# A change to a kernel

A Trainium2 kernel in Tile for eight cores. Each change is traced through the code before it is run; then its result is given, and at the end why.

## The inputs

From the reference program:

~~~python
kernel_name = 'mk_recurrent_d1_jaxref_r4_0cc78c'
_drawn_inputs = setup_float32
def setup_float32(seed: int=0):
    np.random.seed(seed)
    _w = jnp.asarray
    def _L0_attn_setup():
        import jax, jax.numpy as jnp
        import numpy as np
        B, S, D = (2, 512, 1024)
        NH, NKV = (32, 8)
        HD = D // NH
        NREP = NH // NKV
        SCALE = HD ** (-0.5)
        key = jax.random.key(0)
        kx, kq, kk, kv, ko = jax.random.split(key, 5)
        s = 0.02
        return {'x': jax.random.normal(kx, (B, S, D), dtype=jnp.float32), 'wq': jax.random.normal(kq, (D, NH * HD), dtype=jnp.float32) * s, 'wk': jax.random.normal(kk, (D, NKV * HD), dtype=jnp.float32) * s, 'wv': jax.random.normal(kv, (D, NKV * HD), dtype=jnp.float32) * s, 'wo': jax.random.normal(ko, (NH * HD, D), dtype=jnp.float32) * s}
    _L0_attn_in = _L0_attn_setup()
    def _L0_ffn_setup():
        import jax, jax.numpy as jnp
        import numpy as np
        B, S, D, O, E, R = (2, 1024, 1024, 1024, 8, 16)
        TOP_K = 2
        SCALING = 32.0 / 16.0
        key = jax.random.key(0)
        k = jax.random.split(key, 6)
        x = jax.random.normal(k[0], (B, S, D), dtype=jnp.float32)
        W_base = jax.random.normal(k[1], (O, D), dtype=jnp.float32) * 0.02
        b_base = jax.random.normal(k[2], (O,), dtype=jnp.float32) * 0.02
        W_router = jax.random.normal(k[3], (E, D), dtype=jnp.float32) * 0.01
        lora_A = jax.random.normal(k[4], (E, R, D), dtype=jnp.float32) * (1.0 / np.sqrt(D))
        lora_B = jax.random.normal(k[5], (E, O, R), dtype=jnp.float32) * 0.02
        return {'x': x, 'W_base': W_base, 'b_base': b_base, 'W_router': W_router, 'lora_A': lora_A, 'lora_B': lora_B}
    _L0_ffn_in = _L0_ffn_setup()
    _d = {'L0_attn_x': _L0_attn_in['x'], 'L0_attn_wq': _L0_attn_in['wq'], 'L0_attn_wk': _L0_attn_in['wk'], 'L0_attn_wv': _L0_attn_in['wv'], 'L0_attn_wo': _L0_attn_in['wo'], 'L0_ffn_W_base': _L0_ffn_in['W_base'], 'L0_ffn_b_base': _L0_ffn_in['b_base'], 'L0_ffn_W_router': _L0_ffn_in['W_router'], 'L0_ffn_lora_A': _L0_ffn_in['lora_A'], 'L0_ffn_lora_B': _L0_ffn_in['lora_B']}
    _x0 = _d['L0_attn_x']
    _d['L0_attn_x'] = jax.random.normal(jax.random.fold_in(jax.random.key(0), 1), (2, 2048, 1024), dtype=_x0.dtype)
    del _x0
    return _d
def setup_float32(seed=0):
    import zlib
    import numpy as np
    out = dict(_drawn_inputs(seed))
    spreads = {}
    factors = {'L0_attn_wq': 8.0,
     'L0_attn_wk': 8.0,
     'L0_attn_wv': 3.862,
     'L0_attn_wo': 3.914,
     'L0_ffn_W_base': 4.694,
     'L0_ffn_b_base': 25.433,
     'L0_ffn_W_router': 8.0,
     'L0_ffn_lora_A': 8.0,
     'L0_ffn_lora_B': 8.0}
    for name, (base, spread) in spreads.items():
        noise = np.random.default_rng([zlib.crc32(name.encode()), seed]).standard_normal(out[name].shape)
        drawn = base * np.exp(spread * noise) if base else spread * noise
        out[name] = jnp.asarray(drawn.astype(out[name].dtype))
    for name, factor in factors.items():
        out[name] = (out[name] * factor).astype(out[name].dtype)
    return out
def setup_inputs():
    return {k: jnp.asarray(v).astype(jnp.bfloat16) for k, v in setup_float32(0).items()}
~~~

## The kernel

This version passes the check below. Parts that the changes do not touch are left out, as marked.

~~~python
import concourse.bass as bass
import concourse.tile as tile
from concourse import mybir
BF = mybir.dt.bfloat16
F32 = mybir.dt.float32
U32 = mybir.dt.uint32
AF = mybir.ActivationFunctionType
ALU = mybir.AluOpType
AX = mybir.AxisListType
ALL = ("core_a", "core_b", "hbm")
GROUP = [list(range(8))]
SCALE = 32.0 ** -0.5
SHIFT = 70.0 / SCALE
NEG = -1.0e30
WARM = 2
LOW = 1.0e-30
LASTPM = 1.001
def input_shard_spec():
    return {
        "L0_attn_wq": (None, ALL),
        "L0_attn_wk": (None, ALL),
        "L0_attn_wv": (None, ALL),
        "L0_ffn_W_base": (ALL, None),
        "L0_ffn_b_base": (ALL,),
        "L0_ffn_lora_B": (None, ALL, None),
    }
def kernel(tc, ins, outs):
# ... lines 28 to 33 left out
    with ExitStack() as es:
        pool = lambda name, bufs: es.enter_context(tc.sbuf_pool(name=name, bufs=bufs))
        cst = pool("cst", 1)
        big = pool("big", 3)
        wk2 = pool("wk2", 2)
        ft = pool("ft", 5)
        sm = pool("sm", 2)
# ... lines 41 to 44 left out
        def T(p, shape, dt, name, tag=None):
            return p.tile(shape, dt, name=name, tag=tag or name)
        E = mybir.EngineType
# ... lines 48 to 50 left out
        def load_x(p):
            if p < 3:
                nc.sync.dma_start(out=xo[p][:], in_=x[bass.ds(row0 + p * 512, 128), :])
            else:
                for b in range(2):
                    nc.sync.dma_start(out=xo[p][64 * b:64 * b + 64, :], in_=x[bass.ds(pid * 64 + 2048 * b + 1536, 64), :])
        def halves_x():
            for b in range(2):
                for n in range(2):
                    nc.sync.dma_start(out=xo[3][64 * n:64 * n + 64, 512 * b:512 * b + 512], in_=x[bass.ds(pid * 64 + 2048 * b + 1536, 64), 512 * n:512 * n + 512])
# ... lines 61 to 65 left out
        nc.sync.dma_start(out=wq[:], in_=ins["L0_attn_wq"][:, :].rearrange("(k p) c -> p k c", p=128))
        wb_in = T(wk2, [128, 1024], BF, "wb_in", tag="yo")
        lb_in = T(cst, [128, 8, 16], BF, "lb_in")
        bcol = T(cst, [128, 1], BF, "bcol")
        la_in = T(wk2, [128, 1024], BF, "la_in", tag="yo")
        wr_in = T(ft, [8, 1024], BF, "wr_in", tag="f")
        def gate_load(t):
            nc.gpsimd.memset(t, 0.0)
        def base_loads():
            gate_load(wb_in[:, 0:1])
            nc.sync.dma_start(out=wb_in[:], in_=ins["L0_ffn_W_base"][:, :])
            nc.sync.dma_start(out=lb_in[:], in_=ins["L0_ffn_lora_B"][:, :, :].rearrange("e o r -> o e r"))
            nc.sync.dma_start(out=bcol[:], in_=ins["L0_ffn_b_base"][:].rearrange("(o a) -> o a", a=1))
        def lora_loads():
            gate_load(xo[2][:, 0:1])
            load_x(2)
            nc.sync.dma_start(out=la_in[:], in_=ins["L0_ffn_lora_A"][:, :, :].flatten_outer_dims())
            nc.sync.dma_start(out=wr_in[:], in_=ins["L0_ffn_W_router"][:, :])
            load_x(3)
        wo = T(cst, [128, 8, 1024], BF, "wo")
        def const(shape, dt, name, fill, *sels, eng=None):
            t = T(cst, shape, dt, name)
            (eng or nc.gpsimd).memset(t[:], fill)
            for pattern, cmp, v, base, cm, rows in sels:
                nc.gpsimd.affine_select(out=t[rows, :], in_=t[rows, :], pattern=pattern, compare_op=cmp, fill=v, base=base, channel_multiplier=cm)
            return t
        def zeros(shape, name, eng):
            t = T(cst, shape, BF, name)
            fl = t[:]
            if len(shape) == 3:
                fl = fl.rearrange("p a b -> p (a b)")
            eng.memset(fl.bitcast(U32), 0)
            return t
# ... lines 99 to 103 left out
        KT = [zeros([128, 4, 128], f"KT{b}", nc.vector) for b in range(2)]
        mbt = [zeros([128, 4, 128], f"mbt{b}", nc.vector) for b in range(2)]
        KA = [T(cst, [128, 2048], BF, f"KA{b}") for b in range(2)]
        for b in range(2):
            nc.gpsimd.memset(KA[b][:].bitcast(U32), 0x3F803F80)
        QA = [[None, None], [None, None]]
        V = [T(cst, [128, 16, 34], BF, f"V{b}") for b in range(2)]
        xT = [T(cst, [128, 9, 128], BF, f"xT{p}") for p in range(4)]
        RS = [T(cst, [128, 2], F32, f"RS{p}") for p in range(4)]
        VAL, VE, STT = {}, {}, {}
        def own_t(p, ks):
            if ks[0] == 0:
                PTR[p] = T(ps_s, [128, 8, 128], BF, "ptr", tag="pS")
            pt = PTR[p]
            for k in ks:
                nc.tensor.transpose(pt[:, k, :], xo[p][:, 128 * k:128 * k + 128], ident[:])
            nc.scalar.copy(xT[p][:, ks[0]:ks[-1] + 1, :], pt[:, ks[0]:ks[-1] + 1, :])
        PTR = {}
        def stat_half(p, h):
            if h == 0:
                STT[p] = T(sm, [128, 2, 6], F32, "st")
            nc.vector.bn_stats(STT[p][:, h, :], xo[p][:, 512 * h:512 * h + 512])
        def stat_pow(p):
            mv = T(sm, [128, 2], F32, "mv")
            nc.vector.bn_aggr(mv[:], STT[p][:])
            vals = T(cst, [128, 3], F32, f"vals{p}")
            ve = T(cst, [128, 1], F32, f"ve{p}")
            nc.vector.tensor_scalar(ve[:], mv[:, 1:2], 1e-5, None, op0=ALU.add)
            nc.gpsimd.tensor_tensor(vals[:, 1:2], ve[:], mhalf[:], op=ALU.pow)
            nc.vector.tensor_copy(vals[:, 0:1], mv[:, 0:1])
            nc.vector.tensor_copy(S9[p][:, 6:7], vals[:, 0:1])
            VAL[p], VE[p] = vals, ve
        def s9_step(p, n):
            vals, s9 = VAL[p], S9[p]
            if n == 0:
                nc.vector.tensor_tensor(vals[:, 2:3], VE[p][:], vals[:, 1:2], op=ALU.mult)
            elif n == 1:
                nc.vector.tensor_copy(s9[:, 0:3], vals[:])
            else:
                nc.vector.tensor_tensor(s9[:, 3:6], vals[:], s9[:, 0:3], op=ALU.subtract)
        def stat_rows(p, early=False):
            pt = T(ps_s, [128, 128], BF, "ptr1", tag="pS") if early else T(ps_m, [128, 128], BF, "ptr1", tag="m")
            nc.tensor.transpose(pt[:], S9[p][:], ident[:])
            return pt
        def stat_copy(p, pt):
            nc.vector.tensor_copy(xT[p][:, 8, :], pt[:])
        def stat_rs(p):
            nc.vector.tensor_copy(RS[p][:, 0:1], VAL[p][:, 1:2])
            nc.vector.tensor_scalar(RS[p][:, 1:2], VAL[p][:, 1:2], 0.5, None, op0=ALU.mult)
        def gather(*pairs, before=None, between=None, middle=None):
            with tc.collective(replica_groups=GROUP, shared_outs=[d[:] for d, _ in pairs], sems=len(pairs)) as cc:
# ... lines 155 to 158 left out
                for n, (dst, src) in enumerate(pairs):
                    incs.append(cc.remote_dma_broadcast_einops(dst[:].rearrange("p r k t -> p r (k t)"), src[:].rearrange("p k t -> p (k t)"), remote_sem=sems[n], repeat="R p f -> S p R f"))
                    if n == 0 and between is not None:
                        between()
                if middle is not None:
                    middle[0]()
                for n, (dst, src) in enumerate(pairs):
                    cc.wait_inc(sems[n], incs[n], acquire=[dst[:]])
                    if n == 0 and middle is not None:
                        middle[1]()
        xall = [T(big, [128, 8, 9, 128], BF, f"xa{p}", tag="big") for p in range(3)]
        C = {}
        w9 = T(cst, [128, 192], BF, "w9")
        wbT = T(cst, [128, 10, 128], BF, "wbT")
        def sum_columns(srcT, n, name):
            o9 = T(cst, [n, 128], BF, name)
            nc.vector.memset(o9[:].bitcast(U32), 0)
            pcs = T(ps_m, [n, 1], F32, "pcs", tag="m")
            for k in range(8):
                nc.tensor.matmul(pcs[:], srcT(k), onesq[:, 0:1], start=(k == 0), stop=(k == 7))
            cs = T(sm, [n, 1], F32, name + "s")
            nc.vector.tensor_scalar(cs[:], pcs[:], -1.0, None, op0=ALU.mult)
            nc.vector.tensor_copy(o9[:, 0:1], cs[:])
            nc.vector.tensor_copy(o9[:, 3:4], cs[:])
            nc.vector.tensor_tensor(o9[:, 6:7], cs[:], o9[:, 0:1], op=ALU.subtract)
            return o9
        def weight_sums():
            pc = T(ps_m, [128, 192], F32, "pc", tag="m")
            for k in range(8):
                nc.tensor.matmul(pc[:, 128:192], onesq[:], wkv[:, k, :], start=(k == 0), stop=(k == 7))
            for k in range(8):
                nc.tensor.matmul(pc[:, 0:128], onesq[:], wq[:, k, :], start=(k == 0), stop=(k == 7))
            return pc
        def weight_rows(pc):
            chi = T(cst, [128, 192], BF, "chi")
            nc.vector.tensor_copy(chi[:], pc[:])
            clo = T(cst, [128, 192], F32, "clo")
            nc.vector.tensor_tensor(clo[:], pc[:], chi[:], op=ALU.subtract)
            nc.vector.tensor_scalar(clo[:], clo[:], C["cB"][:], None, op0=ALU.mult)
            nc.vector.scalar_tensor_tensor(w9[:], chi[:], C["cA"][:], clo[:], op0=ALU.mult, op1=ALU.add)
        wball = T(cst, [128, 8, 10, 128], BF, "wball")
        laT = T(cst, [128, 9, 136], BF, "laT")
        PASS, LAT = 0.263, 0.22
        clk = {"pe": 0.0, "act": 0.0, "dve": 0.0}
        slots = [0.0, 0.0]
        INF = 1.0e9
        owner = [None]
        deferred = []
        def pe(us):
            clk["pe"] += us
        def dve(us, after=None):
            t = max(clk["dve"], clk["pe"] + LAT if after is None else after) + us
            clk["dve"] = t
            return t
        def act(us, after=None):
            t = max(clk["act"], clk["pe"] + LAT if after is None else after) + us
            clk["act"] = t
            return t
        def copy(out_, in_, act_us, dve_us, after=None):
            base = clk["pe"] + LAT if after is None else after
            if max(clk["act"], base) + act_us < max(clk["dve"], base) + dve_us:
                nc.scalar.copy(out_, in_)
                return act(act_us, after)
            nc.vector.tensor_copy(out_, in_)
            return dve(dve_us, after)
        def take():
            i = min((0, 1), key=lambda j: slots[j])
            slots[i] = INF
            return i
        def free(t, i):
            slots[i] = t + LAT
        def close():
            owner[0] = None
        QS, RB, KVS, QT, MT, KVT = {}, {}, {}, {}, {}, {}
        LATE = []
        def tok(p, b, k):
            return xall[p][:, :, k, 64 * b:64 * b + 64] if p == 3 else xall[p][:, 4 * b:4 * b + 4, k, :]
        def project_kv(p, pre=None):
# ... lines 237 to 267 left out
            for k in range(4 if pre is not None else 0, 9):
                for b in range(2):
                    nc.tensor.matmul(pkv[64 * b:64 * b + 64, :], wkv[:, k, :] if k < 8 else w9[:, 128:192], tok(p, b, k), start=(k == 0), stop=(k == 8))
                if k % 3 == 2 and k < 8 and pre is None:
                    yield 3, None, 0
            close()
            kvs = T(wk2, [128, 512], BF, "kvs")
            def spread_kt(b):
                kr = slice(64 * b, 64 * b + 32)
                for g in range(4):
                    nc.vector.tensor_copy(KT[b][32 * g:32 * g + 32, g, :], kvs[kr, 0:128])
                dve(0.4)
            def spread(b):
                kr = slice(64 * b, 64 * b + 32)
                nc.vector.tensor_copy(KA[b][0:32, c], kvs[kr, :])
                nc.vector.tensor_copy(KA[b][64:96, c], kvs[kr, :])
                dve(0.4)
            for b in range(2):
                r = slice(64 * b, 64 * b + 64)
                nc.vector.tensor_tensor(kvs[r, :], pkv[r, :], rb[b][r, :], op=ALU.mult)
                t = dve(0.6)
                if p == 0 and b == 0:
                    spread_kt(0)
            free(t, sl)
# ... lines 292 to 294 left out
            else:
                LATE.extend([lambda: spread(0), lambda: spread_kt(1), lambda: spread(1)])
            KVS[p], KVT[p] = kvs, t
        def project_v(p):
            yield 1, "small", KVT[p]
            sl = take()
            kvs = KVS[p]
            pv = T(ps_m, [128, 4, 4, 32], BF, "pvt", tag="m")
            for j in range(4):
                nc.tensor.transpose(pv[:, j, :, :].rearrange("t a d -> t (a d)"), kvs[:, 128 * j:128 * j + 128], ident[:])
            for bb in range(2):
                nc.vector.tensor_copy(V[bb][:, 4 * p:4 * p + 4, 0:32], pv[:, :, 2 * bb + 1, :])
            free(dve(0.3), sl)
        def project_q(p, b, pre=None):
# ... lines 309 to 316 left out
            for k in range(4 if pre is not None else 0, 9):
                nc.tensor.matmul(pq[:], wq[:, k, :] if k < 8 else w9[:, 0:128], tok(p, b, k), start=(k == 0), stop=(k == 8))
                if k % 3 == 2 and k < 8 and pre is None:
                    yield 3, None, 0
            close()
            qs = T(wk2, [128, 512], BF, f"qs{b}")
            nc.vector.tensor_tensor(qs[:], pq[:], RB[b, p][:], op=ALU.mult)
            t = dve(0.6)
            if sl is not None:
                free(t, sl)
            for h in range(4):
                if p == 0 and b == 1:
                    nc.gpsimd.tensor_copy(QA[b][h // 2][64 * (h % 2):64 * (h % 2) + 32, c], qs[32 * h:32 * h + 32, :])
                elif p < 3:
# ... lines 331 to 336 left out
        def standin(p, b):
            qs = QS[b, p]
            c = slice(512 * p, 512 * p + 512)
            mx = T(sm, [128, 4, 4], F32, "mx")
            first = p == 0 and b == 0
            if first:
                sa = T(ps_s, [128, 1024], F32, "psxa", tag="pS")
            groups = [(0,), (1,), (2, 3)] if p == 0 else [(0, 1), (2, 3)]
            todo = []
            for grp in groups:
                small = not first or grp[0] == 2
                yield 1, "small" if small else None, QT[b, p]
                sl = take() if small else None
                diag = p == 0 and grp[0] == 0
                nk = 128 if diag else 64
                n = len(grp) * 4 * nk
                if not small:
                    ps = sa[:, 512 * grp[0]:512 * grp[0] + n]
                else:
                    ps = T(ps_m, [128, n], F32, "psx", tag="m")[:]
                ps = ps.rearrange("p (a h k) -> p a h k", h=4, k=nk)
                for j, i in enumerate(grp):
                    nc.tensor.matmul(ps[:, j], qs[:, 128 * i:128 * i + 128], KT[b][:, :, 0:nk], start=True, stop=True)
                def reduce(grp=grp, ps=ps, diag=diag, sl=sl):
                    if diag:
                        tmp = T(ft, [128, 4, 128], F32, "tmpm", tag="f")
                        nc.vector.tensor_tensor(tmp[:], ps[:, 0], cmask[:].rearrange("p (o q) -> p o q", o=1).to_broadcast([128, 4, 128]), op=ALU.add)
                        nc.vector.tensor_reduce(mx[:, 0, :], tmp[:], axis=AX.X, op=ALU.max)
                        dve(0.6)
                    else:
                        nc.vector.tensor_reduce(mx[:, grp[0]:grp[0] + len(grp), :], ps, axis=AX.X, op=ALU.max)
                    t = dve(0.6)
                    if sl is not None:
                        free(t, sl)
                if first:
                    todo.append(reduce)
                else:
                    reduce()
            for fn in todo:
                fn()
            yield from shift_rows(p, b, mx, SHIFT)
        def shift_rows(p, b, mx, shift):
# ... lines 379 to 389 left out
            for h in range(4):
                r = 64 * (h % 2) + 32
                if p == 0 and h % 2:
                    nc.scalar.copy(QA[b][h // 2][r:r + 1, c], pm[32 * h:32 * h + 1, :])
                else:
                    nc.vector.tensor_copy(QA[b][h // 2][r:r + 1, c], pm[32 * h:32 * h + 1, :])
            t = dve(1.35)
            free(t, sl)
            MT[p, b] = t + LAT
        def exact_rows(p, b):
            mx = T(sm, [128, 4, 4], F32, "mx")
# ... lines 401 to 420 left out
        PT = {}
        def units_of(p, b):
            us = []
            for kb in range(4 * p):
                for pr in range(2):
                    us.append([(kb, pr, 0, 0)])
            d = 4 * p
            us += [[(d, pr, 0, 0)] for pr in range(2)]
            us += [[(d + 3, pr, 384, 0), (d + 1, pr, 128, 128)] for pr in range(2)]
            us += [[(d + 2, 0, 256, 0), (d + 2, 1, 256, 256)]]
            return us
        def scores(p, b, unit):
            pS = T(ps_s, [128, 2, 512], F32, "pS")
            P = T(ptp, [128, 2, 512], BF, "P")
            diag = []
            for kb, pr, off, at in unit:
                n = 512 - off
                mask = p == 0 and kb == 0
                for g in range(2):
                    r = slice(64 * g, 64 * g + 64)
                    nc.tensor.matmul(pS[:, g, at:at + n], KA[b][r, 128 * kb:128 * kb + 128], QA[b][pr][r, 512 * p + off:512 * p + 512], start=True, stop=not mask, tile_position=(64 * g, 0))
                if mask:
                    for g in range(2):
                        r = slice(64 * g, 64 * g + 64)
                        nc.tensor.matmul(pS[:, g, 0:128], MA[r, :], MB[r, :], start=False, stop=True, tile_position=(64 * g, 0))
                if kb >= 4 * p:
                    diag.append(at)
                for g in range(2):
                    PT[p, b, kb, 2 * pr + g] = (P, g, at - off)
            nc.scalar.activation(P[:], pS[:], AF.Exp, scale=SCALE)
            if not diag:
                return None
            def clamp():
                n = len(diag)
                st = diag[1] - diag[0] if n == 2 else 128
                v = P[:].rearrange("p g (c q) -> p g c q", q=st)[:, :, 0:n, 0:128]
                nc.vector.tensor_tensor(v, v, dmask[:].rearrange("p (a c q) -> p a c q", a=1, c=1).to_broadcast([128, 2, n, 128]), op=ALU.min)
            return clamp
        def values(p, b, unit):
            if unit[0][0] == 0 and unit[0][1] == 0:
                if b == 0:
                    if p < 3:
                        attT[p] = T(wk2, [128, 2, 512], BF, "attT")
                    else:
                        attT[p] = T(wk2, [128, 2, 8, 66], BF, "attT3", tag="attT")
                        nc.vector.memset(attT[p][:, :, :, 64:66], 0.0)
                acc[0] = T(ps_o, [128, 2, 4, 33], F32, "po")
                acc[1] = T(ps_o, [128, 2, 4, 33], F32, "pl")
                for t in range(2):
                    nc.tensor.matmul(acc[t][:].rearrange("p i h d -> p (i h d)"), zero[:], wq[:].rearrange("p k c -> p (k c)")[:, 0:264], start=True, stop=False)
            d = 4 * p
            for kb, pr, off, at in unit:
                for i in range(off // 128, 4):
                    for h in (2 * pr, 2 * pr + 1):
                        P, g, sh = PT[p, b, kb, h]
                        c = sh + 128 * i
                        nc.tensor.matmul(acc[i // 2][:, i % 2, h, :], P[:, g, c:c + 128], V[b][:, kb, 0:33], start=False, stop=(h == 3 and ((kb == d + 1 and i == 1) or (kb == d + 2 and i == 3))))
        AT = {}
        def normalise(p, b, parts):
            if (p, b) not in AT:
                AT[p, b] = (T(wk2, [128, 4, 4, 32], BF, "at"), T(sm, [128, 4, 4, 1], F32, "rl"))
            at, rl = AT[p, b]
            for i in parts:
                sl = slice(2 * i, 2 * i + 2)
                nc.vector.reciprocal(rl[:, sl], acc[i][:, :, :, 32:33])
                nc.vector.tensor_tensor(at[:, sl], acc[i][:, :, :, 0:32], rl[:, sl].to_broadcast([128, 2, 4, 32]), op=ALU.mult)
        def to_features(p, b, t, parts):
            yield 0.5 * len(parts), "small", t
            sl = take()
            at, rl = AT[p, b]
            c = slice(256 * parts[0], 256 * parts[-1] + 256)
            pa = T(ps_m, [128, 256 * len(parts)], BF, "pa", tag="m")
            for i in range(2 * len(parts)):
                nc.tensor.transpose(pa[:, 128 * i:128 * i + 128], at[:, 2 * parts[0] + i, :, :].rearrange("p h d -> p (h d)"), ident[:])
            last = (p, b) == (3, 1) and parts[-1] == 1 and not exact
            def running_min():
                nc.vector.tensor_tensor(flag[:], flag[:], rl[:].rearrange("p a b c -> p (a b c)"), op=ALU.min)
            if last:
                running_min()
                low = T(sm, [128, 1], F32, "low")
                nc.vector.tensor_reduce(low[:], flag[:], axis=AX.X, op=ALU.min)
                nc.vector.tensor_scalar(attT[p][:, b, :, 64], low[:].to_broadcast([128, 8]), LOW, None, op0=ALU.is_lt)
            if p < 3:
                nc.vector.tensor_copy(attT[p][:, b, c], pa[:])
            else:
                nc.vector.tensor_copy(attT[p][:, b, 4 * parts[0]:4 * parts[-1] + 4, 0:64], pa[:].rearrange("p (r t) -> p r t", t=64))
            free(dve(0.35), sl)
            if parts[-1] == 1:
                if p == 3:
                    exchange_half(b)
                elif b == 1:
                    exchange(p)
                if not last and not exact:
                    running_min()
        exact = []
        G = [T(cst, [128, 1024], BF, f"G{p}") for p in range(4)]
        def gate(p, wait):
            yield 2.5, "small", wait
            sl = take()
            pr_ = T(ps_m, [128, 136], F32, "prt", tag="m")
            for k in range(9):
                nc.tensor.matmul(pr_[:], xT[p][:, k, :], laT[:, k, :], start=(k == 0), stop=(k == 8))
            lg = T(sm, [128, 8], F32, "lg")
            nc.vector.tensor_scalar(lg[:], pr_[:, 128:136], RS[p][:, 0:1], None, op0=ALU.mult)
            m8 = T(sm, [128, 8], F32, "m8")
            i8 = T(sm, [128, 8], U32, "i8")
            nc.vector.max_with_indices(m8[:], i8[:], lg[:])
            d = T(sm, [128, 1], F32, "d")
            nc.vector.tensor_tensor(d[:], m8[:, 0:1], m8[:, 1:2], op=ALU.subtract)
            t = dve(0.6)
            fi = T(sm, [128, 2], F32, "fi")
            nc.vector.tensor_copy(fi[:], i8[:, 0:2])
            e1 = T(sm, [128, 8], F32, "e1")
            nc.vector.tensor_scalar(e1[:], iota8[:], fi[:, 0:1], None, op0=ALU.is_equal)
            e2 = T(sm, [128, 8], F32, "e2")
            nc.vector.tensor_scalar(e2[:], iota8[:], fi[:, 1:2], None, op0=ALU.is_equal)
            dve(0.3)
            th = T(sm, [128, 1], F32, "th")
            nc.scalar.activation(th[:], d[:], AF.Tanh, scale=0.5)
            yield 0, None, act(0.25, t) + LAT
            w1 = T(sm, [128, 2], F32, "w1")
            nc.vector.tensor_scalar(w1[:, 0:1], th[:], 1.0, None, op0=ALU.add)
            nc.vector.tensor_scalar(w1[:, 1:2], th[:], -1.0, 1.0, op0=ALU.mult, op1=ALU.add)
            nc.vector.tensor_scalar(e1[:], e1[:], w1[:, 0:1], None, op0=ALU.mult)
            wt = T(sm, [128, 8], F32, "wt")
            nc.vector.scalar_tensor_tensor(wt[:], e2[:], w1[:, 1:2], e1[:], op0=ALU.mult, op1=ALU.add)
            hw = T(sm, [128, 8, 16], BF, "hw")
            nc.vector.tensor_tensor(hw[:], pr_[:, 0:128].rearrange("p (e r) -> p e r", e=8), wt[:].rearrange("p (e o) -> p e o", o=1).to_broadcast([128, 8, 16]), op=ALU.mult)
            t = dve(0.5)
            free(t, sl)
            yield 0.3, "small", t + LAT
            sl = take()
            hT = T(sm, [128, 128], BF, "hT")
            pth = T(ps_m, [128, 128], BF, "pth", tag="m")
            nc.tensor.transpose(pth[:], hw[:].rearrange("p e r -> p (e r)"), ident[:])
            nc.vector.tensor_copy(hT[:], pth[:])
            th_ = dve(0.15) + LAT
            free(th_, sl)
            if p == 3:
                for b in range(2):
                    for n in range(2):
                        nc.vector.tensor_copy(RSB[b][64 * n:64 * n + 64, :], RS[3][64 * b:64 * b + 64, :])
                halves_x()
                dve(0.3)
            for n in range(2):
                yield 3, "acc", 0
                sl = take()
                pf = T(ps_m, [128, 512], F32, "pf", tag="m")
                def add(w, k, **flags):
                    if p == 3:
                        for m in range(2):
                            nc.tensor.matmul(pf[64 * m:64 * m + 64, :], w[:, 64 * n:64 * n + 64], wball[:, 4 * m:4 * m + 4, k, :], **flags)
                    else:
                        nc.tensor.matmul(pf[:], w, wball[:, 4 * n:4 * n + 4, k, :], **flags)
                for k in range(8):
                    add(xT[p][:, k, :], k, start=(k == 0), stop=False)
                    if k == 2:
                        yield 3, None, 0
                    if k == 5:
                        yield 4, None, th_
                add(xT[p][:, 8, :], 9, start=False, stop=False)
                add(hT[:], 8, start=False, stop=True)
                close()
                tt = T(ft, [128, 512], F32, "tt", tag="f")
                nc.scalar.activation(tt[:], pf[:], AF.Tanh, scale=(RSB[n] if p == 3 else RS[p])[:, 1:2])
                yield 0, None, act(0.49) + LAT
                nc.vector.scalar_tensor_tensor(G[p][:, 512 * n:512 * n + 512], tt[:], 1.0, pf[:], op0=ALU.add, op1=ALU.mult)
                free(dve(0.6), sl)
            gated.add(p)
        gated, wo_loaded, lora_done = set(), [], []
        RSB = [T(cst, [128, 2], F32, f"RSB{b}") for b in range(2)]
        AR = {}
        def exchange(p):
            ar = T(wk2, [128, 8, 128], BF, "ar")
            AR[p] = ar
            with tc.collective(replica_groups=GROUP, shared_outs=[ar[:]], sems=1) as cc:
                (s,) = cc.sems
                inc = cc.remote_dma_broadcast_einops(ar[:], attT[p][:].rearrange("p b (j t) -> p (b j) t", t=128), remote_sem=s, rearrange="R p S f -> S p R f")
                cc.wait_inc(s, inc, acquire=[ar[:]])
        def exchange_half(b):
            ar = T(wk2, [128, 8, 66], BF, "arh", tag="ar")
            AR[3, b] = ar
            with tc.collective(replica_groups=GROUP, shared_outs=[ar[:]], sems=1) as cc:
                (s,) = cc.sems
                inc = cc.remote_dma_broadcast_einops(ar[:], attT[3][:, b], remote_sem=s, rearrange="R p S f -> S p R f")
                cc.wait_inc(s, inc, acquire=[ar[:]])
        def finish_half(b):
            ar = AR[3, b]
            yo = T(wk2, [128, 512], BF, "yoh", tag="yo")
            yield 3, "acc", XT[3, b]
            sl = take()
            pp = T(ps_m, [128, 512], F32, "pp", tag="m")
            for k in range(8):
                for n in range(2):
                    nc.tensor.matmul(pp[64 * n:64 * n + 64, :], ar[:, k, 0:64], wo[:, k, 512 * n:512 * n + 512], start=(k == 0), stop=(k == 7))
                if k % 3 == 2:
                    yield (3 if k == 2 else 2), None, 0
            close()
            parts = 2 if b == 1 else 1
            w = 512 // parts
            oa = [T(big, [128, 8, w], BF, f"oah{b}", tag="big") for _ in range(parts)]
            with tc.collective(replica_groups=GROUP, shared_outs=[o[:] for o in oa], sems=parts) as cc:
                incs = []
                for m in range(parts):
                    c = slice(512 * b + w * m, 512 * b + w * m + w)
                    v = slice(w * m, w * m + w)
                    y = T(ft, [128, w], F32, "y", tag="f")
                    nc.vector.scalar_tensor_tensor(y[:], pp[:, v], RSB[b][:, 0:1], G[3][:, c], op0=ALU.mult, op1=ALU.mult)
                    free(dve(0.6 / parts), sl)
                    nc.vector.tensor_tensor(yo[:, v], y[:], xo[3][:, c], op=ALU.add)
                    dve(0.6 / parts)
                    incs.append(cc.remote_dma_broadcast_einops(oa[m][:], yo[:, v], remote_sem=cc.sems[m], repeat="R p f -> S p R f"))
                for m in range(parts):
                    cc.wait_inc(cc.sems[m], incs[m], acquire=[oa[m][:]])
            for m in range(parts):
                for n in range(2):
                    nc.sync.dma_start(out=out[b, 1536:2048, 512 * n + w * m:512 * n + w * m + w].rearrange("(r t) o -> t r o", t=64), in_=oa[m][64 * n:64 * n + 64, :, :])
        def finish(p):
            ar = AR[p]
            yo = T(wk2, [128, 1024], BF, "yo")
            for n in range(2):
                cols = slice(512 * n, 512 * n + 512)
                yield 3, "acc", XT[p]
                sl = take()
                pp = T(ps_m, [128, 512], F32, "pp", tag="m")
                for k in range(8):
                    nc.tensor.matmul(pp[:], ar[:, k, :], wo[:, k, cols], start=(k == 0), stop=(k == 7))
                    if k % 3 == 2:
                        yield (3 if k == 2 else 2), None, 0
                close()
                y = T(ft, [128, 512], F32, "y", tag="f")
                nc.vector.scalar_tensor_tensor(y[:], pp[:], RS[p][:, 0:1], G[p][:, cols], op0=ALU.mult, op1=ALU.mult)
                free(dve(0.6), sl)
                nc.vector.tensor_tensor(yo[:, cols], y[:], xo[p][:, cols], op=ALU.add)
                dve(0.6)
            oa = T(big, [128, 8, 1024], BF, f"oa{p}", tag="big")
            with tc.collective(replica_groups=GROUP, shared_outs=[oa[:]], sems=1) as cc:
                (s,) = cc.sems
                inc = cc.remote_dma_broadcast_einops(oa[:], yo[:], remote_sem=s, repeat="R p f -> S p R f")
                cc.wait_inc(s, inc, acquire=[oa[:]])
            for b in range(2):
                nc.sync.dma_start(out=out[b, 512 * p:512 * p + 512, :].rearrange("(j t) o -> t j o", t=128), in_=oa[:, 4 * b:4 * b + 4, :])
        def load_wo():
            yield 0, None, 0
            nc.vector.tensor_copy(wo[:, 0, 0:1], QS[0, 1][:, 0:1])
            dve(0.07)
            nc.sync.dma_start(out=wo[:], in_=ins["L0_attn_wo"][:, :].rearrange("(k p) c -> p k c", p=128))
            wo_loaded.append(1)
        def lora_weights():
            yield 2, "small", 13.5
            sl = take()
            pt = T(ps_m, [128, 8, 128], BF, "ptr", tag="m")
            for k in range(8):
                nc.tensor.transpose(pt[:, k, :], la_in[:, 128 * k:128 * k + 128], ident[:])
            nc.vector.tensor_copy(laT[:, 0:8, 0:128], pt[:])
            free(dve(0.6), sl)
            yield 1, "small", 0
            sl = take()
            pt = T(ps_m, [128, 8, 8], BF, "ptr8", tag="m")
            for k in range(8):
                nc.tensor.transpose(pt[:, k, :], wr_in[:, 128 * k:128 * k + 128], ident[0:8, 0:8])
            nc.vector.tensor_copy(laT[:, 0:8, 128:136], pt[:])
            free(dve(0.1), sl)
            yield 1, "small", clk["dve"] + LAT
            sl = take()
            la9 = sum_columns(lambda k: laT[:, k, 0:128], 128, "la9")
            free(dve(0.2), sl)
            dve(0.6)
            yield 1, "small", 0
            sl = take()
            wr9 = sum_columns(lambda k: laT[:, k, 128:136], 8, "wr9")
            free(dve(0.2), sl)
            t = dve(0.6)
            yield 1, "small", t + LAT
            sl = take()
            pt = T(ps_m, [128, 136], BF, "ptr3", tag="m")
            nc.tensor.transpose(pt[:, 0:128], la9[:], ident[:])
            nc.tensor.transpose(pt[:, 128:136], wr9[:], ident[0:8, 0:8])
            nc.vector.tensor_copy(laT[:, 8, :], pt[:])
            free(dve(0.15), sl)
            lora_done.append(1)
        def run(*gens):
            for g in gens:
                for _ in g:
                    pass
        def base_weights():
            yield 2, None, 7.0
            pt = T(ps_s, [128, 8, 128], BF, "ptr", tag="pS")
            for k in range(8):
                nc.tensor.transpose(pt[:, k, :], wb_in[:, 128 * k:128 * k + 128], ident[:])
            nc.scalar.copy(wbT[:, 0:8, :], pt[:])
            act(0.904)
            yield 0.5, "small", clk["act"] + LAT
            sl = take()
            o9 = sum_columns(lambda k: wbT[:, k, :], 128, "wb9")
            free(dve(0.2), sl)
            t = dve(0.4)
            nc.vector.tensor_copy(o9[:, 2:3], bcol[:])
            nc.vector.tensor_copy(o9[:, 5:6], bcol[:])
            t = dve(0.15)
            yield 0.5, "small", t + LAT
            sl = take()
            pt = T(ps_m, [128, 2, 128], BF, "ptr2", tag="m")
            nc.tensor.transpose(pt[:, 0, :], lb_in[:].rearrange("o e r -> o (e r)"), ident[:])
            nc.tensor.transpose(pt[:, 1, :], o9[:], ident[:])
            nc.vector.tensor_copy(wbT[:, 8:10, :], pt[:])
            free(dve(0.2), sl)
            gather((wball, wbT))
            WT.append(max(clk["pe"] + 2.0, GT[1]) + 7.3)
        def own_piece(p):
            yield 2, "small", 15.0
            sl = take()
            pt = T(ps_m, [128, 8, 128], BF, "ptr", tag="m")
            for k in range(8):
                nc.tensor.transpose(pt[:, k, :], xo[p][:, 128 * k:128 * k + 128], ident[:])
            free(copy(xT[p][:, 0:8, :], pt[:], 0.904, 1.13), sl)
            stat_half(p, 0)
            dve(0.6, 0)
            yield 0, None, 0
            stat_half(p, 1)
            stat_pow(p)
            t = dve(1.0, 0) + 0.7
            yield 0, None, t
            for n in range(3):
                s9_step(p, n)
            stat_rs(p)
            t = dve(0.7)
            yield 0.3, "small", t + LAT
            sl = take()
            stat_copy(p, stat_rows(p))
            free(dve(0.13), sl)
            gather((xall[p], xT[p]))
            gathered.add(p)
            GT[p] = max(clk["pe"] + 2.0, WT[0] if p == 2 else GT[2]) + (7.0 if p == 3 else 7.5)
        def last_piece():
            xall.append(T(big, [128, 8, 9, 128], BF, "xa3", tag="big"))
            yield from own_piece(3)
        def pieces(t, ks):
            return t[:, :, ks.start:ks.stop, :].rearrange("p r k t -> p r (k t)")
        def send(cc, n, dst, src, ks):
            return cc.remote_dma_broadcast_einops(pieces(dst, ks), src[:, ks.start:ks.stop, :].rearrange("p k t -> p (k t)"), remote_sem=cc.sems[n], repeat="R p f -> S p R f")
        LO, HI, ALLK = range(0, 4), range(4, 9), range(0, 9)
        with tc.collective(replica_groups=GROUP, shared_outs=[xall[0][:], xall[1][:]], sems=3) as cc:
            own_t(0, range(0, 4))
            stat_half(0, 0)
            stat_half(0, 1)
# ... lines 767 to 802 left out
            for n in range(3):
                s9_step(1, n)
            stat_copy(1, stat_rows(1, early=True))
            stat_rs(1)
            inc2 = send(cc, 2, xall[1], xT[1], ALLK)
            lora_loads()
            QA[0][1] = zeros([128, 2048], "QA01", nc.gpsimd)
            C["cmask"] = const([128, 128], F32, "cmask", 0.0, ([[-1, 128]], ALU.is_ge, NEG, 0, 1, full))
            for b in range(2):
                nc.gpsimd.memset(V[b][:, :, 32:34], 2.0)
            for pr in range(2):
                QA[1][pr] = zeros([128, 2048], f"QA1{pr}", nc.gpsimd)
            g0, g1 = slice(0, 64), slice(64, 128)
            C["MA"] = const([128, 128], BF, "MA", 1.0, *[([[1, 128]], ALU.is_ge, 0.0, -1, -2, g) for g in (g0, g1)])
            C["MB"] = const([128, 128], BF, "MB", -30000.0, *[([[-1, 128]], ALU.is_ge, 0.0, 0, 2, g) for g in (g0, g1)])
            C["dmask"] = const([128, 128], BF, "dmask", 3.0e38, ([[1, 128]], ALU.is_ge, 0.0, 0, -1, full))
            C["zero"] = const([128, 128], BF, "zero", 0.0)
            C["flag"] = const([128, 16], F32, "flag", 1.0)
            C["iota8"] = T(cst, [128, 8], F32, "iota8")
            nc.gpsimd.iota(C["iota8"][:], pattern=[[1, 8]], base=0, channel_multiplier=0, allow_small_or_imprecise_dtypes=True)
            cc.wait_inc(cc.sems[1], inc1, acquire=[pieces(xall[0], HI)])
            cc.wait_inc(cc.sems[2], inc2, acquire=[xall[1][:]])
        sel, cA, cB, cmask, MA, MB, dmask, zero, flag, iota8 = (C[n] for n in ("sel", "cA", "cB", "cmask", "MA", "MB", "dmask", "zero", "flag", "iota8"))
        prologue.close()
        main = ExitStack()
        main.enter_context(tc.manual_schedule(engines={E.PE, E.Activation, E.DVE, E.Pool}))
        flag, iota8 = C["flag"], C["iota8"]
        GT, XT, WT = {0: 0.0, 1: 11.0, 2: INF, 3: INF}, {}, []
        gathered = {1}
        units = [(p, b, u) for p in range(4) for b in range(2) for u in units_of(p, b)]
        N = len(units)
        start = {}
        for i, (p, b, u) in enumerate(units):
            start.setdefault((p, b), i)
        class Stream:
            def __init__(self, loose):
                self.loose = loose
                self.items = []
                self.cur = None
                self.next = None
            def add(self, when, make, need=None):
                self.items.append((when, make, need))
            def head(self, i):
                while self.cur is None and self.items:
                    able = [n for n, (when, make, need) in enumerate(self.items) if i >= when and (need is None or need())]
                    if not able or (able[0] and not self.loose):
                        return None
                    self.cur = self.items.pop(able[0])[1]()
                    self.next = next(self.cur, None)
                    if self.next is None:
                        self.cur = None
                return self.next if self.cur is not None else None
            def step(self):
                pe(self.next[0] * PASS)
                self.next = next(self.cur, None)
                if self.next is None:
                    self.cur = None
        ST = {n: Stream(n == "B") for n in "NSLAB"}
        def start_time(n, i):
            h = ST[n].head(i)
            if h is None:
                return INF
            if h[1] == "acc" and owner[0] not in (None, n):
                return INF
            t = h[2]
            if h[1] is not None:
                t = max(t, min(slots))
            return t
        def do(n):
            h = ST[n].next
            if h[1] == "acc":
                owner[0] = n
            ST[n].step()
        exp_done, pv_ready, clamps = {}, {}, []
        pvq = []
        state = {"i": 0, "norm": 0.0, "passes": 0.0}
        def run_clamps(force=None):
            while clamps and (clamps[0][1] <= clk["pe"] + 0.1 or (force is not None and clamps[0][0] <= force)):
                j, t, fn = clamps.pop(0)
                fn()
                pv_ready[j] = dve(0.33, t) + LAT
        def do_scores(n):
            for _ in range(n):
                i = state["i"]
                p, b, u = units[i]
                for j in (i - 2,):
                    if j in exp_done:
                        clk["pe"] = max(clk["pe"], exp_done[j] + 0.1)
                fn = scores(p, b, u)
                pe(0.263 + (0.109 if _ == 0 else 0))
                exp_done[i] = act(0.904)
                pv_ready[i] = exp_done[i] + LAT
                if fn is not None:
                    clamps.append((i, exp_done[i] + LAT, fn))
                    pv_ready[i] = INF
                pvq.append(i)
                state["i"] += 1
            pe(0.109)
        def scores_time():
            i = state["i"]
            if i >= N or len(pvq) > 4:
                return INF
            t = 0.0
            for j in (i, min(i + 1, N - 1)):
                p, b, u = units[j]
                if (p, b) not in MT:
                    return INF
                t = max(t, MT[p, b])
            if i >= 2:
                t = max(t, exp_done[i - 2], exp_done[i - 1] - 0.45)
            return t
        def do_pv():
            j = pvq.pop(0)
            run_clamps(j)
            p, b, u = units[j]
            values(p, b, u)
            pe(0.2)
            early = (p, b) == (3, 1)
            if early and u[0][0] == 4 * p + 3 and u[0][1] == 1:
                run_clamps(N)
                normalise(p, b, (0,))
                t = dve(0.5) + LAT
                ST["N"].add(0, lambda: to_features(p, b, t, (0,)))
            if u[0][0] == 4 * p + 2:
                parts = (1,) if early else (0, 1)
                normalise(p, b, parts)
                t = dve(0.5 * len(parts)) + LAT
                state["norm"] = t
                ST["N"].add(0, lambda: to_features(p, b, t, parts))
                XT[(p, b) if p == 3 else p] = t + 6.0
        def pv_time():
            if not pvq:
                return INF
            j = pvq[0]
            if j != state["i"] - 1 or True:
                t = pv_ready[j]
            p, b, u = units[j]
            if t >= INF:
                t = exp_done[j] + 0.7
            if u[0][0] == 0 and u[0][1] == 0:
                t = max(t, state["norm"])
            return t
        def keep_warm(n):
            warm = T(ps_m, [128, 512], F32, "warm", tag="m")
            for _ in range(n):
                nc.tensor.matmul(warm[:], ident[:], KA[0][:, 0:512], start=True, stop=True)
            pe(n * PASS)
        S = ST["S"]
        def drive(gen, last=False):
            for passes, kind, ready in gen:
                if last and passes == LASTPM:
                    return ready
                clk["pe"] = max(clk["pe"], ready, min(slots) if kind else 0.0)
                pe(passes * PASS)
        clk["pe"] = 3.6
        drive(project_kv(0, early["kv"]))
        drive(project_q(0, 0, early[0]))
        drive(project_q(0, 1, early[1]))
        first_standin = standin(0, 0)
        ready = drive(first_standin, last=True)
        L = ST["L"]
        L.cur = base_weights()
        L.next = next(L.cur)
        L.step()
        S.cur, S.next = first_standin, (LASTPM, "small", ready)
        ST["A"].add(0, lambda: project_v(0))
        S.add(0, lambda: standin(0, 1))
        for p in range(1, 4):
            w = start[p - 1, 0]
            ST["A"].add(w, lambda p=p: project_kv(p), lambda p=p: p in gathered)
            ST["A"].add(w, lambda p=p: project_v(p))
            for b in range(2):
                ST["A"].add(w, lambda p=p, b=b: project_q(p, b))
                S.add(w, lambda p=p, b=b: standin(p, b), lambda p=p, b=b: (b, p) in QS)
        B = ST["B"]
        ST["L"].add(0, lambda: own_piece(2), lambda: (0, 1) in MT)
        ST["L"].add(0, last_piece, lambda: (1, 0) in MT)
        GATE_AT = (0, 21, 50, 78)
        FINISH_AT = (10, 89, 85)
        B.add(0, lambda: finish_half(0), lambda: (3, 0) in AR and 3 in gated)
        for p in (2, 1, 0):
            B.add(FINISH_AT[p], lambda p=p: finish(p), lambda p=p: p in AR and p in gated and wo_loaded)
        B.add(0, lora_weights, lambda: (0, 1) in MT)
        B.add(0, load_wo, lambda: (0, 1) in QS and WT)
        for p in range(4):
            B.add(GATE_AT[p], lambda p=p: gate(p, WT[0]), lambda p=p: WT and lora_done)
        PACE = {0: 4.70, 1: 1.59, 2: 1.77, 3: 1.92}
        CAP = 4.78
        passes = 0.0
        target = 0.0
        while state["i"] < N or pvq or any(ST[n].head(N) is not None or ST[n].items for n in "NSLAB"):
            i = state["i"]
            now = clk["pe"]
            run_clamps()
            ts = scores_time()
            tv = pv_time()
            tf = {n: start_time(n, i) for n in "NSLAB"}
            lim = now + 0.02
            pick = None
            paced = passes >= target or i >= N
            if ts <= lim and paced:
                pick = "scores"
            elif len(pvq) > 3 and tv <= lim:
                pick = "pv"
            else:
                for n in "NLSAB":
                    if tf[n] <= lim:
                        pick = n
                        break
                if pick is None and tv <= lim:
                    pick = "pv"
                if pick is None:
                    cand = [(tv + 0.01, "pv"), (ts, "scores")] + [(tf[n], n) for n in "NSLAB"]
                    t, pick = min(cand)
                    assert t < INF, (i, N, pvq, tf, slots, owner)
                    clk["pe"] = max(now, t)
            if pick == "scores":
                n = 2 if i + 1 < N else 1
                target += n * PACE[units[i][0]]
                passes = max(passes, target - CAP)
                do_scores(n)
                if i >= N - 9:
                    keep_warm(2)
            elif pick == "pv":
                do_pv()
            else:
                passes += ST[pick].next[0]
                do(pick)
        keep_warm(6)
        run(finish_half(1))
        fs = T(sm, [128, 1], F32, "fs")
        nc.vector.tensor_reduce(fs[:], AR[3, 1][:, :, 64], axis=AX.X, op=ALU.add)
        fb = T(sm, [128, 1], BF, "fb")
        nc.vector.tensor_copy(fb[:], fs[:])
        pn = T(ps_m, [1, 1], F32, "pn", tag="m")
        nc.tensor.matmul(pn[:], fb[:], onesq[:, 0:1], start=True, stop=True)
        count = T(sm, [1, 1], mybir.dt.int32, "count")
        nc.vector.tensor_copy(count[:], pn[:])
        main.close()
        flagged = nc.values_load(count[0:1, 0:1], min_val=0, max_val=1024)
        with tc.If(flagged > 0):
            exact.append(1)
            for d in (AR, AT, PT):
                d.clear()
            for p in range(4):
                for b in range(2):
                    run(exact_rows(p, b))
                    for u in units_of(p, b):
                        clamp = scores(p, b, u)
                        if clamp is not None:
                            clamp()
                        values(p, b, u)
                    normalise(p, b, (0, 1))
                    run(to_features(p, b, 0.0, (0, 1)))
                    if p == 3:
                        run(finish_half(b))
                if p < 3:
                    run(finish(p))
~~~

## The check

Each version is built for the chip and then run in the instruction-level simulator with its race detector on. The run must end, and the outputs must be finite and agree with the reference within bounds. A version can fail by a data race, a semaphore race, a deadlock, NaN or inf, wrong values, a read of memory that it has not written, or a refusal by the build. The simulator fills memory that was never written with NaN and refuses most reads of bytes that still belong to an earlier tile. Tile gives a tile its slot at its first write; tiles of one tag take their slots in the order in which the code first writes them, while other ready work may be reordered; a deadlock over slots is found when the kernel is built. The race detector takes semaphore waits and drains, with what follows from them, as order. Queue order serves between TensorE's matmuls and transposes, except in the row-tile case below; on another engine it does not order a compute instruction's write after an earlier compute instruction's read, whatever the distance. It also counts as data races, when nothing orders them, two engines on one PSUM bank and 32-partition quadrant, reads included; two matmuls from different row tiles of one tiling mode into one bank and quadrant; and two Pool instructions in which different Q7 cores both read or both write the same 16 partitions, the cores being counted from each operand's start partition. A wait on an engine's compute instruction covers its earlier compute instructions. Most reads of SBUF or PSUM bytes last written under another tensor's name are refused, padding included.

## Change 1, to the kernel above

~~~diff
--- before.py
+++ after.py
@@ -598,7 +598,7 @@
                 inc = cc.remote_dma_broadcast_einops(ar[:], attT[p][:].rearrange("p b (j t) -> p (b j) t", t=128), remote_sem=s, rearrange="R p S f -> S p R f")
                 cc.wait_inc(s, inc, acquire=[ar[:]])
         def exchange_half(b):
-            ar = T(wk2, [128, 8, 66], BF, "arh", tag="ar")
+            ar = T(wk2, [128, 8, 66], BF, "arh")
             AR[3, b] = ar
             with tc.collective(replica_groups=GROUP, shared_outs=[ar[:]], sems=1) as cc:
                 (s,) = cc.sems
@@ -965,7 +965,7 @@
         L.next = next(L.cur)
         L.step()
         S.cur, S.next = first_standin, (LASTPM, "small", ready)
-        ST["A"].add(0, lambda: project_v(0))
+        ST["A"].add(0, lambda: project_v(0), lambda: (0, 0) in MT)
         S.add(0, lambda: standin(0, 1))
         for p in range(1, 4):
             w = start[p - 1, 0]
@@ -977,17 +977,17 @@
         B = ST["B"]
         ST["L"].add(0, lambda: own_piece(2), lambda: (0, 1) in MT)
         ST["L"].add(0, last_piece, lambda: (1, 0) in MT)
-        GATE_AT = (0, 21, 50, 78)
-        FINISH_AT = (10, 89, 85)
+        GATE_AT = (0, 21, 50, 98)
+        FINISH_AT = (0, 133, 136)
         B.add(0, lambda: finish_half(0), lambda: (3, 0) in AR and 3 in gated)
         for p in (2, 1, 0):
-            B.add(FINISH_AT[p], lambda p=p: finish(p), lambda p=p: p in AR and p in gated and wo_loaded)
+            B.add(FINISH_AT[p], lambda p=p: finish(p), lambda p=p: p in AR and p in gated and wo_loaded and 3 in gathered)
         B.add(0, lora_weights, lambda: (0, 1) in MT)
         B.add(0, load_wo, lambda: (0, 1) in QS and WT)
         for p in range(4):
             B.add(GATE_AT[p], lambda p=p: gate(p, WT[0]), lambda p=p: WT and lora_done)
-        PACE = {0: 4.70, 1: 1.59, 2: 1.77, 3: 1.92}
-        CAP = 4.78
+        PACE = {0: 4.52, 1: 0.00, 2: 1.77, 3: 2.24}
+        CAP = 3.96
         passes = 0.0
         target = 0.0
         while state["i"] < N or pvq or any(ST[n].head(N) is not None or ST[n].items for n in "NSLAB"):
~~~

### Trace

1. Hunks in order.
 - `exchange_half`: the tile `ar` `[128, 8, 66]` BF moves from tag `ar` to its own tag `arh` in `wk2` (2 bufs). One tile is 8*66*2 = 1056 B, so 2112 B per partition are added.
 - Stream A: `project_v(0)` gains `lambda: (0, 0) in MT`. This touches `kvs`, PSUM `pvt` (tag `m`) and `V`.
 - `GATE_AT[3]` goes 78 to 98. `FINISH_AT` goes (10, 89, 85) to (0, 133, 136).
 - `finish(p)` also needs `3 in gathered`. This touches tags `ar`, `yo`, `f`, `big`, `m`.
 - `PACE` and `CAP` change the emission order.

2. Unit counts. `units_of` gives 8p + 5 entries: 5, 13, 21, 29, times two batches, so N = 10 + 26 + 42 + 58 = 136. Starts are (0,0)=0, (0,1)=5, (1,0)=10, (2,0)=36, (3,0)=78, (3,1)=107. Does `FINISH_AT[2]` = 136 ever become true? After the last scores `state["i"]` is 136, and `i >= when` holds. The loop continues while `ST[n].items` is non-empty, so `finish(2)` is still emitted before `keep_warm(6)`.

3. Tag `ar`. The writers left are `exchange(0)`, `exchange(1)`, `exchange(2)`, with two slots. The third needs the release of AR[0], which is sure to come if `finish(0)` is emitted before `exchange(2)`, which follows the last values of p = 2, about i = 78. Can `finish(0)` be that late? It needs 0 in AR (about i = 10), gate 0, `wo_loaded`, and `3 in gathered`. `last_piece` needs `(1, 0) in MT`, which unit 10's scores need as well, so it starts around there. In the loose B list `finish(0)` stands ahead of every gate once able. A unit costs 0.904 on ACT against about 0.37 + 0.2 on PE, leaving roughly 1.2 filler passes a unit even with `PACE[1]` = 0. Units of p = 2 demand 1.77 each, about 74 in all. `finish(0)` costs 16 passes, a gate about 23, one piece's A work about 30. These fit before i = 78.

4. Under the old tag, would holding AR[1] and AR[2] until 133 and 136 have mattered? `exchange_half(0)` near i = 107 would have needed a third slot. The new `arh` tag has two slots for exactly two tiles, AR[3,0] and AR[3,1], so neither waits. `finish_half` reads `AR[3, b]` and the tail reads `AR[3, 1][:, :, 64]`; both follow the dictionary, not the tag. The `tc.If` branch repeats the two halves after the first pair's readers were emitted.

5. Tag `big`, 3 slots, in code order: xa0, xa1, xa2, xa3, oa0, oah0, oa1, oa2, then two oah1. xa3 takes xa0's slot, whose readers were driven before the loop. `3 in gathered` puts oa0 after xa3; it takes xa1's slot, read last by `project_q(1, 1)`, which A may run from i = 0 and which outranks B in "NLSAB". oah0 uses xa2's slot, finished with before i = 78. oa1 at i >= 133 uses xa3's slot, whose last reader `project_q(3, 1)` precedes MT[3,1], required at unit 107. oa2 uses oa0's, freed by its output DMAs. No tile waits on a later-emitted reader in this order.

6. `project_v(0)` is the sensitive edit. `values` reads `V[b][:, kb, 0:33]`; only column 32 onward comes from the memset of 2.0, while 0:32 come from `project_v`. Nothing in `pv_time` tests that it was emitted. For p >= 1 the A stream is strict: `project_kv(p)`, `project_v(p)`, `project_q(p, b)`, and MT[p,b] follows QS; so scores imply V. For p = 0 that argument is missing, so could the first `do_pv` come ahead?

7. First trips. Before MT[0,0] exists `scores_time` is INF and `pvq` is empty, so no `values` can be emitted. When `shift_rows` ends it does `free(t, sl)` and `MT[p, b] = t + LAT`; the slot's time t + LAT equals MT. From then A is able, with KVT[0] past. If the other slot is free, L or S may take it. With both slots in the future nothing is within `lim`, and `min(cand)` decides: (MT, "A") sorts before (MT, "S") and (MT, "scores"). So `project_v(0)` is emitted at or before the first scores.

8. If the 0.02 slack lets scores through first, two units go out. target = 9.04, passes = 9.04 - 3.96 = 5.08, so further scores are unpaced. `pvq` has 2 entries, so pv is picked only after every filler. Its time is about exp_done + 0.7, some 2.2 after MT, while a slot is due at MT and another about one reduction later. A needs one such slot for one pass, and ties on a future slot go to "A". The order holds on this estimate, though hidden yields in `shift_rows` keep the times approximate. Across engines, the copy into V and the reading matmul are ordered by Tile's tracked dependency.

9. `kvs` has two slots and `project_v(0)` still precedes `project_kv(1)` in A, so kvs(0) is read before any reuse. The `LATE` consumer is left out; the edit does not name it.

10. PSUM tag `m`. `keep_warm(2)` runs for i >= 127 without taking a scheduler slot, and now `finish(1)` can hold `pp` open from 133. Can both tiles be held? By then A, S and L are finished, and `to_features` takes and frees within one step. B holds at most one. The warm tile uses the other, whose readers were already emitted. `owner` bars a second accumulating stream.

11. `gate(3)` at 98: `finish_half(0)` requires `3 in gated`, so `RSB`, `G[3]` and the reloaded `xo[3]` are still written first. `yo` tiles are filled by one B generator at a time; `finish_half(1)` runs after the loop.

12. `PACE[1]` = 0 leaves `target` unchanged. Unpaced scores stay in `cand` with a finite time, so the assertion on `t < INF` is not met by pacing. The gates' conditions form no cycle: `gathered` depends on MT, never on a finish.

13. Space grows by about 2 KiB; the pool total cannot be formed with lines left out. No operand shape or semaphore count changes.

14. Weighing: no fault is established. The riskiest access is the first read of `V[b][:, 0, 0:32]` in `values(0, 0)`; it is closed by the tie in `min(cand)` together with `MT[p, b] = t + LAT`. Remaining doubt lies in the modelled times and the space total. The forecast is a pass.

Verdict before the run: it passes the check (chance of passing: 85 in 100).

### Result

The version passed the check.

## Why change 1 passed

A near version deadlocked:

~~~text
concourse.bass_interp.DeadlockException: Deadlock detected!
Tile arh_2957 (needed by I-2958, InstRemoteDMABroadcastHostgenTriggerAnt from kernel.py::603) is waiting for a slot of tag 'ar' of pool 'wk2' (bufs=2); all of that tag's slots are held by ar_1602, ar_2426.
If the tiles on a line above must be live at the same time, raise bufs= for their tag or give some of them another tag.
Core 0, ins I-2959, InstRegisterAlu from kernel.py::603 deadlocked waiting for instruction I-2958, InstRemoteDMABroadcastHostgenTriggerAnt from kernel.py::603 to start in instruction I-2959
[cut]
~~~

From that version to this one:

~~~diff
--- before.py
+++ after.py
@@ -599,5 +599,5 @@
                 cc.wait_inc(s, inc, acquire=[ar[:]])
         def exchange_half(b):
-            ar = T(wk2, [128, 8, 66], BF, "arh", tag="ar")
+            ar = T(wk2, [128, 8, 66], BF, "arh")
             AR[3, b] = ar
             with tc.collective(replica_groups=GROUP, shared_outs=[ar[:]], sems=1) as cc:
~~~

The change holds `finish(1)` back until i is at least 133 and `finish(2)` until i = 136 through `FINISH_AT = (0, 133, 136)`. `AR[1]` and `AR[2]` therefore stay live until then, each in a slot of tag `ar` in `wk2`, which has two. `exchange_half(0)` comes after the last values of (3, 0), near i = 107, and needs a slot while both are held.

In the near version that tile still had `tag="ar"`. The message says so: `arh_2957` waits for a slot of tag `ar`, "all of that tag's slots are held by ar_1602, ar_2426". The message gives only names, but the code leaves the tiles of `exchange(1)` and `exchange(2)`: tiles of a tag are first written in code order, so a slot had to be released before `exchange(2)` could write, and `finish(1)` is not emitted until i is at least 133, so that slot was `AR[0]`'s. Their release depends on the matmuls of `finish(1)` and `finish(2)`. `finish_half(0)` stands ahead of both in stream B and is able once `gate(3)` is done, so by the printed order its matmuls come before theirs on TensorE, whose order `tc.manual_schedule` fixes. They read `AR[3, 0]` and so wait for the very broadcast that lacks a slot, and the wait closes on itself.

The line that prevents it is `ar = T(wk2, [128, 8, 66], BF, "arh")`: the default tag is the name, so the two half tiles have two slots of their own. In the kernel before the change the shared tag was harmless because `FINISH_AT = (10, 89, 85)` let `finish(2)` and `finish(1)` be emitted before unit 107.

The deciding rule, that tiles of one tag share `bufs` slots, stands in the code's tags and in the message.

On a chip. No chip run of this version is shown, and a pass in the simulator leaves that open.

The trace in hindsight. The forecast was right. Steps 3 and 4 decided it: three writers remain on `ar`, and step 4 asks whether holding `AR[1]` and `AR[2]` would have starved `exchange_half(0)` and answers with the `arh` tag, which is the near version's failure exactly. The counts of step 2 (5, 13, 21, 29 units; N = 136; starts 78 and 107) recompute correctly. Steps 7 and 8 rest on modelled times with `shift_rows` partly left out, and step 3's claim that `finish(0)` is emitted before `exchange(2)` on an estimate of passes. The result settles that V was written before its first read, that `finish(0)` came in time for `exchange(2)`, and that the `big` slots and the space total held in this build; it does not show whether `project_v(0)` came before the first scores, as step 7 concludes.

To carry over. When a change postpones the readers of tiles in a shared tag, count the tiles of that tag live at each later first write against `bufs`, and check that a tile moved out gets its own tag with enough slots.
